# A change to a kernel

A Trainium2 kernel in Tile. Each change is traced through the code before it is run; then its result is given, and at the end why.

## The inputs

The reference program's inputs, by name, type and shape:

~~~text
x: float32 [4, 1024, 512]
cond_1024: float32 [4, 512]
mask_BxS_bf1: bool [4, 1024]
L0_cond_torus_dist: float32 [1, 1024, 1024]
L0_cond_ln1_g: float32 [512]
L0_cond_ln1_b: float32 [512]
L0_cond_Wqkv: float32 [512, 1536]
L0_cond_Wout: float32 [512, 512]
L0_cond_torus_scale: float32 [16]
L0_cond_ln2_g: float32 [512]
L0_cond_ln2_b: float32 [512]
L0_cond_W1: float32 [512, 2048]
L0_cond_b1: float32 [2048]
L0_cond_W2: float32 [2048, 512]
L0_cond_b2: float32 [512]
L0_cond_Wt: float32 [512, 1024]
L0_cond_bt: float32 [1024]
L1_cond_g1: float32 [512]
L1_cond_w_ada1: float32 [1024, 512]
L1_cond_b_ada1: float32 [1024]
L1_cond_w_qkv: float32 [1536, 512]
L1_cond_b_qkv: float32 [1536]
L1_cond_w_proj: float32 [512, 512]
L1_cond_b_proj: float32 [512]
L1_cond_g2: float32 [512]
L1_cond_w_ada2: float32 [1024, 512]
L1_cond_b_ada2: float32 [1024]
L1_cond_w_fc1: float32 [2048, 512]
L1_cond_b_fc1: float32 [2048]
L1_cond_w_fc2: float32 [512, 2048]
L1_cond_b_fc2: float32 [512]
~~~

## The kernel

This version passes the check below.

~~~python
from contextlib import ExitStack
import concourse.bass as bass
import concourse.tile as tile
from concourse import mybir
from concourse._compat import with_exitstack
from concourse.masks import make_identity
F32 = mybir.dt.float32
BF16 = mybir.dt.bfloat16
U8 = mybir.dt.uint8
AF = mybir.ActivationFunctionType
ALU = mybir.AluOpType
AX = mybir.AxisListType
PSUM = bass.MemoryType.PSUM
DRAM = bass.MemoryType.DRAM
P = 128
B, L, D, H, F = 4, 1024, 512, 16, 2048
HD = D // H
KT = D // P
FT = F // P
LT = L // P
NT = B * LT
NHG = D // P
HPG = H // NHG
QC = 256
NQ = QC // P
EPS = 1e-5
RMS_EPS = 1e-6
BIG = 1e30
MAGIC = 12582912.0
SCALE = float(HD) ** -0.5
@with_exitstack
def two_blocks(ctx: ExitStack, tc: tile.TileContext, a: dict, out: bass.AP):
    nc = tc.nc
    const = ctx.enter_context(tc.tile_pool(name="const", bufs=1))
    dram = ctx.enter_context(tc.tile_pool(name="dram", bufs=1, space=DRAM))
    def column(name, n):
        t = const.tile([P, n], F32, name=f"col_{name}")
        nc.scalar.dma_start(t, a[name].rearrange("(t p) -> p t", p=P))
        return t
    def row(pool, name, parts=P):
        v = a[name]
        t = pool.tile([parts, v.shape[0]], F32, name=f"row_{name}")
        nc.scalar.dma_start(t, v.partition_broadcast(parts))
        return t
    ident = const.tile([P, P], F32, name="ident")
    make_identity(nc, ident)
    identb = const.tile([P, P], BF16, name="identb")
    nc.vector.tensor_copy(identb, ident)
    ones = const.tile([P, P], F32, name="ones")
    nc.gpsimd.memset(ones, 1.0)
    eps_ln = const.tile([P, 1], F32, name="eps_ln")
    nc.gpsimd.memset(eps_ln, EPS)
    eps_rms = const.tile([P, 1], F32, name="eps_rms")
    nc.gpsimd.memset(eps_rms, RMS_EPS)
    g1c, b1c = column("L0_cond_ln1_g", KT), column("L0_cond_ln1_b", KT)
    g2c, b2c = column("L0_cond_ln2_g", KT), column("L0_cond_ln2_b", KT)
    btc = column("L0_cond_bt", 2 * KT)
    bf1c = column("L0_cond_b1", FT)
    tscale = row(const, "L0_cond_torus_scale")
    mod_a = const.tile([P, KT, B], F32, name="mod_a")
    mod_b = const.tile([P, KT, B], F32, name="mod_b")
    ada_rows = {
        n: [dram.tile([2, D], F32, name=f"ada{n}_{b}") for b in range(B)] for n in (1, 2)
    }
    x1 = [dram.tile([P, D], F32, name=f"x1_{t}") for t in range(NT)]
    def copy(i, o, x):
        if i % 2:
            nc.vector.tensor_copy(o, x)
        else:
            nc.scalar.copy(o, x)
    def norm_stats(small, xs):
        n = len(xs)
        mv = small.tile([P, n, 2], F32, name="mv")
        for i, x in enumerate(xs):
            st = small.tile([P, 6], F32, name="bnst")
            nc.vector.bn_stats(st, x)
            nc.vector.bn_aggr(mv[:, i, :], st)
        rstd = small.tile([P, n], F32, name="rstd")
        nc.scalar.activation(rstd, mv[:, :, 1], AF.Sqrt, bias=eps_ln)
        nc.vector.reciprocal(rstd, rstd)
        return mv, rstd
    def rms_stats(small, junk, xs):
        n = len(xs)
        rstd = small.tile([P, n], F32, name="rms")
        for i, x in enumerate(xs):
            sq = junk.tile([P, D], F32, name="sq")
            nc.scalar.activation(sq, x, AF.Square, accum_out=rstd[:, i : i + 1])
        nc.scalar.activation(rstd, rstd, AF.Sqrt, bias=eps_rms, scale=1.0 / D)
        nc.vector.reciprocal(rstd, rstd)
        return rstd
    def quantise(small, src, dst, wmean):
        n = src.shape[0]
        am = small.tile([n, 1], F32, name="am")
        nc.vector.tensor_reduce(am, src, AX.X, ALU.max, apply_absolute_value=True)
        nc.vector.tensor_scalar_max(am, am, EPS)
        s = small.tile([n, 1], F32, name="qs")
        nc.vector.reciprocal(s, am)
        nc.vector.tensor_scalar_mul(s, s, 127.0)
        nc.vector.tensor_scalar(src, src, s, MAGIC, ALU.mult, ALU.add)
        nc.gpsimd.tensor_scalar(dst, src, 1.0, -MAGIC, ALU.mult, ALU.add)
        deq = small.tile([n, 1], F32, name="deq")
        nc.vector.tensor_scalar(deq, am, wmean[:n], 1.0 / 127.0, ALU.mult, ALU.mult)
        return deq
    def ternary(stage, small, psum, name, dsts):
        src = a[name].rearrange("(t p) n -> p t n", p=P)
        kt, n = src.shape[1], src.shape[2]
        w = stage.tile([P, kt, n], F32, name="wstage", tag="wstage")
        part = small.tile([P, kt], F32, name=f"part_{name}")
        for t in range(kt):
            nc.sync.dma_start(w[:, t, :], src[:, t, :])
        for t in range(kt):
            nc.vector.tensor_reduce(
                part[:, t : t + 1], w[:, t, :], AX.X, ALU.add, apply_absolute_value=True
            )
        tot = psum.tile([P, kt], F32, name="mm", tag="mm")
        nc.tensor.matmul(tot, lhsT=ones, rhs=part, start=True, stop=True)
        mean = const.tile([P, 1], F32, name=f"mean_{name}")
        nc.vector.tensor_reduce(mean, tot, AX.X, ALU.add)
        nc.vector.tensor_scalar(mean, mean, 1.0 / (kt * P * n), EPS, ALU.mult, ALU.max)
        s = small.tile([P, 1], F32, name=f"ws_{name}")
        nc.vector.reciprocal(s, mean)
        for t in range(kt):
            nc.vector.tensor_scalar(w[:, t, :], w[:, t, :], s, 1.0, ALU.mult, ALU.min)
            nc.vector.tensor_scalar(w[:, t, :], w[:, t, :], -1.0, MAGIC, ALU.max, ALU.add)
            if t % 2:
                nc.gpsimd.tensor_scalar(dsts[t], w[:, t, :], 1.0, -MAGIC, ALU.mult, ALU.add)
            else:
                nc.scalar.activation(dsts[t], w[:, t, :], AF.Copy, bias=-MAGIC)
        return mean
    def attention(pools, b, qkv, softmax, o_tiles):
        small, pts, ots, ps_s, ps_mm, ps_acc = pools
        steps = [
            (hg, qc, j, qi)
            for hg in range(NHG)
            for qc in range(L // QC)
            for j in range(HPG)
            for qi in range(NQ)
        ]
        heads, sums, pt, acc, exps = {}, {}, {}, {}, {}
        def first(step):
            hg, qc, j, qi = step
            if hg not in heads:
                heads[hg] = qkv(hg)
            qT, kT, _ = heads[hg]
            if j == 0 and qi == 0:
                sums[hg, qc] = small.tile([P, NQ, HPG], F32, name="sums")
            rows = slice(j * HD, (j + 1) * HD)
            qt = qc * NQ + qi
            s = ps_s.tile([P, L], F32, name="scores", tag="s")
            for c in range(L // 512):
                nc.tensor.matmul(
                    s[:, bass.ts(c, 512)],
                    lhsT=qT[rows, bass.ts(qt, P)],
                    rhs=kT[rows, bass.ts(c, 512)],
                    start=True,
                    stop=True,
                )
            exps[step] = softmax(s, hg * HPG + j, qt, sums[hg, qc][:, qi, j : j + 1])
        def second(step):
            hg, qc, j, qi = step
            e = exps.pop(step)
            if qi == 0:
                pt[hg, qc, j] = pts.tile([P, LT, QC], F32, name="pt")
            p_t = pt[hg, qc, j]
            for half in range(2):
                tr = ps_mm.tile([P, LT // 2, P], F32, name="tr", tag="mm")
                for k in range(LT // 2):
                    nc.tensor.transpose(
                        tr[:, k, :], e[:, bass.ts(half * (LT // 2) + k, P)], ident
                    )
                nc.vector.tensor_scalar_max(
                    p_t[:, bass.ts(half, LT // 2), bass.ts(qi, P)], tr, 0.0
                )
            if qi < NQ - 1:
                return
            if j == 0:
                acc[hg, qc] = ps_acc.tile([P, QC], F32, name="acc", tag="acc")
            v = heads[hg][2]
            for k in range(LT):
                nc.tensor.matmul(
                    acc[hg, qc][j * HD : (j + 1) * HD, :],
                    lhsT=v[:, k, j * HD : (j + 1) * HD],
                    rhs=p_t[:, k, :],
                    start=(k == 0),
                    stop=(k == LT - 1),
                )
            del pt[hg, qc, j]
            if j < HPG - 1:
                return
            o_t = ots.tile([P, QC], F32, name="o_t")
            nc.scalar.copy(o_t, acc.pop((hg, qc)))
            r = sums.pop((hg, qc))
            nc.vector.reciprocal(r, r)
            nc.vector.tensor_scalar_max(r, r, 0.0)
            tr = ps_mm.tile([P, NQ, P], F32, name="tr_o", tag="mm")
            for q in range(NQ):
                nc.tensor.transpose(tr[:, q, :], o_t[:, bass.ts(q, P)], ident)
            for q in range(NQ):
                nc.vector.tensor_tensor(
                    o_tiles[qc * NQ + q][:, bass.ts(hg, P)].rearrange(
                        "p (j d) -> p j d", j=HPG
                    ),
                    tr[:, q, :].rearrange("p (j d) -> p j d", j=HPG),
                    r[:, q, :].unsqueeze(2).to_broadcast([P, HPG, HD]),
                    ALU.mult,
                )
        lag = 2
        for i in range(len(steps) + lag):
            if i < len(steps):
                first(steps[i])
            if i >= lag:
                second(steps[i - lag])
    with ExitStack() as st:
        wp = st.enter_context(tc.tile_pool(name="l0w", bufs=1))
        wqkv = wp.tile([P, KT, 3 * D], F32, name="wqkv")
        wout = wp.tile([P, KT, D], F32, name="wout")
        dist = wp.tile([P, LT, L], F32, name="dist")
        maskb = wp.tile([P, L], F32, name="maskb")
        xp = st.enter_context(tc.tile_pool(name="l0x", bufs=LT))
        def load_x(b):
            xs = []
            for t in range(LT):
                x = xp.tile([P, D], F32, name="x_in")
                nc.sync.dma_start(x, a["x"][b, bass.ts(t, P), :])
                xs.append(x)
            return xs
        with tc.tile_pool(name="ada", bufs=1) as ap, tc.tile_pool(
            name="ada_st", bufs=2
        ) as stage, tc.tile_pool(name="ada_ps", bufs=2, space=PSUM) as ps:
            gT = ap.tile([P, KT, B], F32, name="gT")
            nc.sync.dma_start(gT, a["condT"].rearrange("(t p) b -> p t b", p=P))
            c = ap.tile([B, D], F32, name="cond")
            nc.sync.dma_start(c, a["cond_1024"])
            wt = ap.tile([P, KT, 2 * D], F32, name="wt")
            nc.sync.dma_start(wt, a["L0_cond_Wt"].rearrange("(t p) n -> p t n", p=P))
            xs = load_x(0)
            nc.scalar.activation(gT, gT, AF.Gelu_apprx_tanh)
            tp_ps = ps.tile([P, 2 * KT, B], F32, name="tp_ps", tag="mm")
            for m in range(2 * KT):
                for k in range(KT):
                    nc.tensor.matmul(
                        tp_ps[:, m, :],
                        lhsT=wt[:, k, bass.ts(m, P)],
                        rhs=gT[:, k, :],
                        start=(k == 0),
                        stop=(k == KT - 1),
                    )
            tp = ap.tile([P, 2 * KT, B], F32, name="tp")
            nc.vector.tensor_tensor(
                tp, tp_ps, btc.unsqueeze(2).to_broadcast([P, 2 * KT, B]), ALU.add
            )
            for o, v in ((mod_a, g1c), (mod_b, b1c)):
                nc.vector.scalar_tensor_tensor(
                    o, tp[:, :KT, :], 1.0, v.unsqueeze(2).to_broadcast([P, KT, B]),
                    ALU.add, ALU.mult,
                )
            nc.vector.tensor_tensor(mod_b, mod_b, tp[:, KT:, :], ALU.add)
            cq = ap.tile([B, D], BF16, name="cq")
            one = ap.tile([P, 1], F32, name="one")
            nc.gpsimd.memset(one, 1.0)
            c_deq = quantise(ap, c, cq, one)
            cqT_ps = ps.tile([P, KT, B], BF16, name="cqT_ps", tag="mm")
            for k in range(KT):
                nc.tensor.transpose(cqT_ps[:, k, :], cq[:, bass.ts(k, P)], identb[:B, :B])
            cqT = ap.tile([P, KT, B], BF16, name="cqT")
            nc.vector.tensor_copy(cqT, cqT_ps)
            for n in (1, 2):
                wb = ap.tile([P, KT, 2 * D], BF16, name=f"wada{n}")
                name = f"L1_cond_w_ada{n}"
                mean = ternary(stage, ap, ps, name, [wb[:, k, :] for k in range(KT)])
                bias = row(ap, f"L1_cond_b_ada{n}", B)
                gain = row(ap, f"L1_cond_g{n}", B)
                deq = ap.tile([B, 1], F32, name=f"deq{n}")
                nc.vector.tensor_tensor(deq, c_deq, mean[:B], ALU.mult)
                emb = ap.tile([B, 2, D], F32, name=f"emb{n}")
                for half in range(2):
                    e_ps = ps.tile([B, D], F32, name="e_ps", tag="mm")
                    for k in range(KT):
                        nc.tensor.matmul(
                            e_ps,
                            lhsT=cqT[:, k, :],
                            rhs=wb[:, k, bass.ts(half, D)],
                            start=(k == 0),
                            stop=(k == KT - 1),
                        )
                    nc.vector.scalar_tensor_tensor(
                        emb[:, half, :], e_ps, deq, bias[:, bass.ts(half, D)],
                        ALU.mult, ALU.add,
                    )
                nc.vector.scalar_tensor_tensor(
                    emb[:, 0, :], emb[:, 0, :], 1.0, gain, ALU.add, ALU.mult
                )
                for b in range(B):
                    nc.sync.dma_start(ada_rows[n][b], emb[b : b + 1, :, :])
        for k in range(KT):
            nc.sync.dma_start(wqkv[:, k, :], a["L0_cond_Wqkv"][bass.ts(k, P), :])
        for t in range(LT):
            nc.sync.dma_start(dist[:, t, :], a["L0_cond_torus_dist"][0, bass.ts(t, P), :])
        nc.sync.dma_start(wout, a["L0_cond_Wout"].rearrange("(t p) n -> p t n", p=P))
        tmp = st.enter_context(tc.tile_pool(name="l0t", bufs=2))
        hp = st.enter_context(tc.tile_pool(name="l0h", bufs=1))
        qkvp = st.enter_context(tc.tile_pool(name="l0qkv", bufs=1))
        sp = st.enter_context(tc.tile_pool(name="l0s", bufs=4))
        pts = st.enter_context(tc.tile_pool(name="l0pt", bufs=2))
        op = st.enter_context(tc.tile_pool(name="l0o", bufs=LT))
        small = st.enter_context(tc.tile_pool(name="l0small", bufs=4))
        ps_s = st.enter_context(tc.tile_pool(name="l0ps_s", bufs=2, space=PSUM))
        ps_mm = st.enter_context(tc.tile_pool(name="l0ps_mm", bufs=3, space=PSUM))
        ps_acc = st.enter_context(tc.tile_pool(name="l0ps_acc", bufs=1, space=PSUM))
        for b in range(B):
            if b:
                xs = load_x(b)
            m8 = tmp.tile([P, L], U8, name="m8", bufs=1)
            nc.sync.dma_start(m8, a["mask"][b].partition_broadcast(P))
            nc.vector.tensor_scalar(maskb, m8, -BIG, BIG, ALU.mult, ALU.add)
            mv, rstd = norm_stats(small, xs)
            hT = hp.tile([P, KT, L], F32, name="hT")
            for half in range(2):
                xh = []
                for t in range(half * 4, half * 4 + 4):
                    x = tmp.tile([P, D], F32, name="xh", bufs=5)
                    nc.vector.tensor_scalar(
                        x, xs[t], mv[:, t, 0:1], rstd[:, t : t + 1], ALU.subtract, ALU.mult
                    )
                    xh.append(x)
                for k in range(KT):
                    tr = ps_mm.tile([P, 4, P], F32, name="tr_x", tag="mm")
                    for i in range(4):
                        nc.tensor.transpose(tr[:, i, :], xh[i][:, bass.ts(k, P)], ident)
                    nc.scalar.activation(
                        hT[:, k, bass.ts(half, 512)],
                        tr.rearrange("p t q -> p (t q)"),
                        AF.Identity,
                        scale=mod_a[:, k, b : b + 1],
                        bias=mod_b[:, k, b : b + 1],
                    )
            def qkv(hg):
                qT = qkvp.tile([P, L], F32, name="qT")
                kT = qkvp.tile([P, L], F32, name="kT")
                v = qkvp.tile([P, LT, P], F32, name="v", bufs=2)
                for half in range(2):
                    for n, o in ((0, qT), (1, kT)):
                        mm = ps_mm.tile([P, 512], F32, name="qk_ps", tag="mm")
                        for k in range(KT):
                            nc.tensor.matmul(
                                mm,
                                lhsT=wqkv[:, k, bass.ds(n * D + hg * P, P)],
                                rhs=hT[:, k, bass.ts(half, 512)],
                                start=(k == 0),
                                stop=(k == KT - 1),
                            )
                        if n == 0:
                            nc.scalar.mul(o[:, bass.ts(half, 512)], mm, -SCALE)
                        else:
                            nc.vector.tensor_copy(o[:, bass.ts(half, 512)], mm)
                    mm = ps_mm.tile([P, 4, P], F32, name="v_ps", tag="mm")
                    for i in range(4):
                        for k in range(KT):
                            nc.tensor.matmul(
                                mm[:, i, :],
                                lhsT=hT[:, k, bass.ts(half * 4 + i, P)],
                                rhs=wqkv[:, k, bass.ds(2 * D + hg * P, P)],
                                start=(k == 0),
                                stop=(k == KT - 1),
                            )
                    nc.scalar.copy(v[:, half * 4 : half * 4 + 4, :], mm)
                return qT, kT, v
            def softmax(s, h, qt, total):
                e = sp.tile([P, L], F32, name="e")
                nc.gpsimd.tensor_scalar(
                    e, dist[:, qt, :], tscale[:, h : h + 1], 1.0, ALU.mult, ALU.mult
                )
                nc.gpsimd.tensor_tensor(e, e, maskb, ALU.add)
                low = small.tile([P, 1], F32, name="low")
                nc.vector.tensor_tensor_reduce(
                    out=e, in0=s, in1=e, op0=ALU.add, op1=ALU.min, scale=1.0,
                    scalar=3.0e38, accum_out=low,
                )
                nc.scalar.activation(e, e, AF.Exp, bias=low, scale=-1.0, accum_out=total)
                return e
            o_tiles = [op.tile([P, D], F32, name="o") for _ in range(LT)]
            attention((small, pts, tmp, ps_s, ps_mm, ps_acc), b, qkv, softmax, o_tiles)
            for t in range(LT):
                tr = ps_mm.tile([P, KT, P], F32, name="tr_ot", tag="mm")
                for k in range(KT):
                    nc.tensor.transpose(tr[:, k, :], o_tiles[t][:, bass.ts(k, P)], ident)
                oT = tmp.tile([P, KT, P], F32, name="oT")
                copy(t, oT, tr)
                mm = ps_mm.tile([P, D], F32, name="out_ps", tag="mm")
                for k in range(KT):
                    nc.tensor.matmul(
                        mm, lhsT=oT[:, k, :], rhs=wout[:, k, :],
                        start=(k == 0), stop=(k == KT - 1),
                    )
                nc.vector.tensor_tensor(xs[t], mm, xs[t], ALU.add)
                nc.sync.dma_start(x1[b * LT + t], xs[t])
    xr_pool = ctx.enter_context(tc.tile_pool(name="xr", bufs=1))
    xr = [xr_pool.tile([P, D], F32, name=f"xr_{t}") for t in range(NT)]
    w1p = ctx.enter_context(tc.tile_pool(name="l1w", bufs=1))
    wq1 = w1p.tile([P, KT, NHG, 3 * P], BF16, name="wq1")
    wp1 = w1p.tile([P, KT, D], BF16, name="wp1")
    with ExitStack() as st:
        wp = st.enter_context(tc.tile_pool(name="f0w", bufs=1))
        w1 = wp.tile([P, KT, F], F32, name="w1")
        w2 = wp.tile([P, FT, D], F32, name="w2")
        hp = st.enter_context(tc.tile_pool(name="f0h", bufs=1))
        tmp = st.enter_context(tc.tile_pool(name="f0t", bufs=3))
        stage = st.enter_context(tc.tile_pool(name="f0st", bufs=1))
        small = st.enter_context(tc.tile_pool(name="f0small", bufs=2))
        ps_mm = st.enter_context(tc.tile_pool(name="f0ps", bufs=4, space=PSUM))
        ps_acc = st.enter_context(tc.tile_pool(name="f0ps_acc", bufs=1, space=PSUM))
        TB = 4
        b2r = row(wp, "L0_cond_b2")
        def norm(blk):
            xs = xr[blk * TB : blk * TB + TB]
            for i, x in enumerate(xs):
                nc.sync.dma_start(x, x1[blk * TB + i])
            mv, rstd = norm_stats(small, xs)
            xh = []
            for i in range(TB):
                x = tmp.tile([P, D], F32, name="xh", bufs=5)
                nc.vector.tensor_scalar(
                    x, xs[i], mv[:, i, 0:1], rstd[:, i : i + 1], ALU.subtract, ALU.mult
                )
                xh.append(x)
            return xh
        def turn(xh):
            hT = hp.tile([P, KT, TB * P], F32, name="hT")
            for k in range(KT):
                tr = ps_mm.tile([P, TB, P], F32, name="tr", tag="mm")
                for i in range(TB):
                    nc.tensor.transpose(tr[:, i, :], xh[i][:, bass.ts(k, P)], ident)
                nc.vector.tensor_scalar(
                    hT[:, k, :], tr.rearrange("p t q -> p (t q)"),
                    g2c[:, k : k + 1], b2c[:, k : k + 1], ALU.mult, ALU.add,
                )
            return hT
        def ffn(blk, hT):
            accs = [ps_acc.tile([P, D], F32, name=f"acc{i}") for i in range(TB)]
            hid = {}
            for f in range(FT + 1):
                if f < FT:
                    mm = ps_mm.tile([P, TB * P], F32, name="h_ps", tag="mm")
                    for k in range(KT):
                        nc.tensor.matmul(
                            mm, lhsT=w1[:, k, bass.ts(f, P)], rhs=hT[:, k, :],
                            start=(k == 0), stop=(k == KT - 1),
                        )
                    hid[f] = tmp.tile([P, TB * P], F32, name="hid")
                    nc.scalar.activation(
                        hid[f], mm, AF.Gelu_apprx_tanh, bias=bf1c[:, f : f + 1]
                    )
                if f:
                    g = hid.pop(f - 1)
                    for i in range(TB):
                        nc.tensor.matmul(
                            accs[i], lhsT=g[:, bass.ts(i, P)], rhs=w2[:, f - 1, :],
                            start=(f == 1), stop=(f == FT),
                        )
            for i in range(TB):
                x = xr[blk * TB + i]
                nc.vector.tensor_tensor(x, accs[i], x, ALU.add)
                nc.gpsimd.tensor_tensor(x, x, b2r, ALU.add)
        xh = norm(0)
        for k in range(KT):
            nc.sync.dma_start(w1[:, k, :], a["L0_cond_W1"][bass.ts(k, P), :])
        for f in range(0, FT, 4):
            nc.sync.dma_start(
                w2[:, f : f + 4, :],
                a["L0_cond_W2"][f * P : (f + 4) * P, :].rearrange("(t p) n -> p t n", p=P),
            )
        hT = turn(xh)
        nblk = NT // TB
        for blk in range(nblk):
            if blk + 1 < nblk:
                xh = norm(blk + 1)
            ffn(blk, hT)
            if blk + 1 < nblk:
                hT = turn(xh)
            if blk == 0:
                mean_q = ternary(
                    stage, small, ps_mm, "w_qkv",
                    [wq1[:, k].rearrange("p g n -> p (g n)") for k in range(KT)],
                )
            if blk == 1:
                mean_p = ternary(
                    stage, small, ps_mm, "w_proj", [wp1[:, k, :] for k in range(KT)]
                )
    def modulate(pool, x, rstd, rows):
        xn = pool.tile([P, D], F32, name="xn")
        nc.vector.scalar_tensor_tensor(xn, x, rstd, rows[:, 0, :], ALU.mult, ALU.mult)
        nc.gpsimd.tensor_tensor(xn, xn, rows[:, 1, :], ALU.add)
        return xn
    def ada_load(pool, n, b):
        t = pool.tile([P, 2, D], F32, name="ada")
        for i in range(2):
            nc.sync.dma_start(t[:, i, :], ada_rows[n][b][i].partition_broadcast(P))
        return t
    with ExitStack() as st:
        cp = st.enter_context(tc.tile_pool(name="a1c", bufs=1))
        bq = row(cp, "b_qkv")
        bp = row(cp, "L1_cond_b_proj")
        adap = st.enter_context(tc.tile_pool(name="a1ada", bufs=2))
        tmp = st.enter_context(tc.tile_pool(name="a1t", bufs=2))
        hp = st.enter_context(tc.tile_pool(name="a1h", bufs=1))
        qkvp = st.enter_context(tc.tile_pool(name="a1qkv", bufs=1))
        sp = st.enter_context(tc.tile_pool(name="a1s", bufs=3))
        pts = st.enter_context(tc.tile_pool(name="a1pt", bufs=2))
        op = st.enter_context(tc.tile_pool(name="a1o", bufs=LT))
        small = st.enter_context(tc.tile_pool(name="a1small", bufs=4))
        ps_s = st.enter_context(tc.tile_pool(name="a1ps_s", bufs=2, space=PSUM))
        ps_mm = st.enter_context(tc.tile_pool(name="a1ps_mm", bufs=3, space=PSUM))
        ps_acc = st.enter_context(tc.tile_pool(name="a1ps_acc", bufs=1, space=PSUM))
        def turn_bf16(i, q, dst):
            tr = ps_mm.tile([P, KT, P], BF16, name="tr_q", tag="mm")
            for k in range(KT):
                nc.tensor.transpose(tr[:, k, :], q[:, bass.ts(k, P)], identb)
            copy(i, dst, tr)
        for b in range(B):
            xs = xr[b * LT : (b + 1) * LT]
            rows = ada_load(adap, 1, b)
            rstd = rms_stats(small, tmp, xs)
            xqT = hp.tile([P, KT, L], BF16, name="xqT")
            deqs = []
            for t in range(LT):
                xn = modulate(tmp, xs[t], rstd[:, t : t + 1], rows)
                xq = tmp.tile([P, D], BF16, name="xq")
                with_deq = small.tile([P, 1], F32, name="deq_x", bufs=2 * LT)
                nc.vector.tensor_copy(with_deq, quantise(small, xn, xq, mean_q))
                deqs.append(with_deq)
                turn_bf16(t, xq, xqT[:, :, bass.ts(t, P)])
            def qkv(hg):
                qT = qkvp.tile([P, L], F32, name="qT")
                kT = qkvp.tile([P, L], F32, name="kT")
                v = qkvp.tile([P, LT, P], F32, name="v", bufs=2)
                cols = bq[:, bass.ts(hg, 3 * P)]
                for half in range(2):
                    tr = ps_s.tile([P, 2, 4, P], F32, name="tr_qk", tag="s")
                    for i in range(4):
                        t = half * 4 + i
                        mm = ps_mm.tile([P, 3 * P], F32, name="qkv_ps", tag="mm")
                        for k in range(KT):
                            nc.tensor.matmul(
                                mm, lhsT=xqT[:, k, bass.ts(t, P)], rhs=wq1[:, k, hg, :],
                                start=(k == 0), stop=(k == KT - 1),
                            )
                        qk = tmp.tile([P, 2 * P], F32, name="qk", bufs=3)
                        nc.vector.scalar_tensor_tensor(
                            qk, mm[:, : 2 * P], deqs[t], cols[:, : 2 * P], ALU.mult, ALU.add
                        )
                        nc.vector.scalar_tensor_tensor(
                            v[:, t, :], mm[:, 2 * P :], deqs[t], cols[:, 2 * P :],
                            ALU.mult, ALU.add,
                        )
                        for n in range(2):
                            nc.tensor.transpose(tr[:, n, i, :], qk[:, bass.ts(n, P)], ident)
                    nc.scalar.mul(
                        qT[:, bass.ts(half, 512)], tr[:, 0].rearrange("p t q -> p (t q)"), SCALE
                    )
                    nc.scalar.copy(
                        kT[:, bass.ts(half, 512)], tr[:, 1].rearrange("p t q -> p (t q)")
                    )
                return qT, kT, v
            def softmax(s, h, qt, total):
                e = sp.tile([P, L], F32, name="e")
                low = small.tile([P, 1], F32, name="low")
                nc.vector.tensor_reduce(low, s, AX.X, ALU.max, negate=True)
                nc.scalar.activation(e, s, AF.Exp, bias=low, accum_out=total)
                return e
            o_tiles = [op.tile([P, D], F32, name="o") for _ in range(LT)]
            attention((small, pts, tmp, ps_s, ps_mm, ps_acc), b, qkv, softmax, o_tiles)
            for t in range(LT):
                oq = tmp.tile([P, D], BF16, name="xq")
                deq = quantise(small, o_tiles[t], oq, mean_p)
                oqT = tmp.tile([P, KT, P], BF16, name="oqT")
                turn_bf16(t, oq, oqT)
                mm = ps_mm.tile([P, D], F32, name="out_ps", tag="mm")
                for k in range(KT):
                    nc.tensor.matmul(
                        mm, lhsT=oqT[:, k, :], rhs=wp1[:, k, :],
                        start=(k == 0), stop=(k == KT - 1),
                    )
                nc.vector.scalar_tensor_tensor(xs[t], mm, deq, xs[t], ALU.mult, ALU.add)
                nc.gpsimd.tensor_tensor(xs[t], xs[t], bp, ALU.add)
    with ExitStack() as st:
        wp = st.enter_context(tc.tile_pool(name="f1w", bufs=1))
        w1 = wp.tile([P, KT, F], BF16, name="wf1")
        w2 = wp.tile([P, FT, D], BF16, name="wf2")
        b1r = row(wp, "L1_cond_b_fc1")
        b2r = row(wp, "L1_cond_b_fc2")
        small = st.enter_context(tc.tile_pool(name="f1small", bufs=4))
        ps_mm = st.enter_context(tc.tile_pool(name="f1ps", bufs=4, space=PSUM))
        ps_tr = st.enter_context(tc.tile_pool(name="f1ps_tr", bufs=2, space=PSUM))
        ps_o = st.enter_context(tc.tile_pool(name="f1ps_o", bufs=2, space=PSUM))
        with tc.tile_pool(name="f1st", bufs=2) as stage:
            mean_1 = ternary(stage, small, ps_mm, "w_fc1", [w1[:, k, :] for k in range(KT)])
            mean_2 = ternary(stage, small, ps_mm, "w_fc2", [w2[:, k, :] for k in range(FT)])
        adap = st.enter_context(tc.tile_pool(name="f1ada", bufs=2))
        tmp = st.enter_context(tc.tile_pool(name="f1t", bufs=3))
        def head(t, rstd, rows):
            xn = modulate(tmp, xr[t], rstd, rows)
            xq = tmp.tile([P, D], BF16, name="xq")
            deq = quantise(small, xn, xq, mean_1)
            tr = ps_tr.tile([P, KT, P], BF16, name="tr_x", tag="tr")
            for k in range(KT):
                nc.tensor.transpose(tr[:, k, :], xq[:, bass.ts(k, P)], identb)
            xqT = tmp.tile([P, KT, P], BF16, name="xqT")
            nc.scalar.copy(xqT, tr)
            h = tmp.tile([P, F], F32, name="h")
            for c in range(F // 512):
                mm = ps_mm.tile([P, 512], F32, name="h_ps", tag="mm")
                for k in range(KT):
                    nc.tensor.matmul(
                        mm, lhsT=xqT[:, k, :], rhs=w1[:, k, bass.ts(c, 512)],
                        start=(k == 0), stop=(k == KT - 1),
                    )
                hc = h[:, bass.ts(c, 512)]
                nc.vector.scalar_tensor_tensor(
                    hc, mm, deq, b1r[:, bass.ts(c, 512)], ALU.mult, ALU.add
                )
                nc.scalar.activation(hc, hc, AF.Gelu)
            hq = tmp.tile([P, F], BF16, name="hq")
            return hq, quantise(small, h, hq, mean_2)
        def tail(t, hq, deq):
            hqT = tmp.tile([P, FT, P], BF16, name="hqT")
            for half in range(2):
                tr = ps_tr.tile([P, FT // 2, P], BF16, name="tr_h", tag="tr")
                for k in range(FT // 2):
                    nc.tensor.transpose(
                        tr[:, k, :], hq[:, bass.ts(half * (FT // 2) + k, P)], identb
                    )
                nc.scalar.copy(hqT[:, bass.ts(half, FT // 2), :], tr)
            mm = ps_o.tile([P, D], F32, name="o_ps", tag="o")
            for k in range(FT):
                nc.tensor.matmul(
                    mm, lhsT=hqT[:, k, :], rhs=w2[:, k, :],
                    start=(k == 0), stop=(k == FT - 1),
                )
            x = xr[t]
            nc.vector.scalar_tensor_tensor(x, mm, deq, x, ALU.mult, ALU.add)
            nc.gpsimd.tensor_tensor(x, x, b2r, ALU.add)
            nc.sync.dma_start(out[t // LT, bass.ts(t % LT, P), :], x)
        before = None
        for b in range(B):
            rows = ada_load(adap, 2, b)
            rstd = rms_stats(small, tmp, xr[b * LT : (b + 1) * LT])
            for t in range(LT):
                now = (b * LT + t, *head(b * LT + t, rstd[:, t : t + 1], rows))
                if before is not None:
                    tail(*before)
                before = now
        tail(*before)
_PLAIN = [
    "x", "cond_1024", "L0_cond_torus_dist", "L0_cond_ln1_g", "L0_cond_ln1_b", "L0_cond_Wqkv",
    "L0_cond_Wout", "L0_cond_torus_scale", "L0_cond_ln2_g", "L0_cond_ln2_b", "L0_cond_W1",
    "L0_cond_b1", "L0_cond_W2", "L0_cond_b2", "L0_cond_Wt", "L0_cond_bt", "L1_cond_g1",
    "L1_cond_b_ada1", "L1_cond_b_proj", "L1_cond_g2", "L1_cond_b_ada2", "L1_cond_b_fc1",
    "L1_cond_b_fc2",
]
def kernel(**inputs):
    import numpy as _np
    import concourse.bacc as _bacc
    from concourse.bass_utils import run_bass_kernel_spmd as _run
    given = {k: _np.asarray(v) for k, v in inputs.items()}
    host = {k: given[k] for k in _PLAIN}
    host["condT"] = given["cond_1024"].T
    host["mask"] = given["mask_BxS_bf1"].view(_np.uint8)
    host["L1_cond_w_ada1"] = given["L1_cond_w_ada1"].T
    host["L1_cond_w_ada2"] = given["L1_cond_w_ada2"].T
    host["w_qkv"] = (
        given["L1_cond_w_qkv"].reshape(3, NHG, P, D).transpose(3, 1, 0, 2).reshape(D, 3 * D)
    )
    host["b_qkv"] = given["L1_cond_b_qkv"].reshape(3, NHG, P).transpose(1, 0, 2).reshape(3 * D)
    host["w_proj"] = given["L1_cond_w_proj"].T
    host["w_fc1"] = given["L1_cond_w_fc1"].T
    host["w_fc2"] = given["L1_cond_w_fc2"].T
    nc = _bacc.Bacc("TRN2", target_bir_lowering=False, num_devices=1)
    arrays, args = {}, {}
    for name, v in host.items():
        v = _np.ascontiguousarray(v)
        arrays[f"in_{name}_dram"] = v
        args[name] = nc.dram_tensor(
            f"in_{name}_dram", v.shape, mybir.dt.from_np(v.dtype), kind="ExternalInput"
        ).ap()
    out = nc.dram_tensor("out_0_dram", (B, L, D), F32, kind="ExternalOutput").ap()
    with tile.TileContext(nc) as tc:
        two_blocks(tc, args, out)
    r = _run(nc, [arrays], core_ids=[0])
    return r.results[0]["out_0_dram"]
~~~

## The check

Each version is built for the chip and then run in the instruction-level simulator with its race detector on. The run must end, and the outputs must be finite and agree with the reference within bounds. A version can fail by a data race, a semaphore race, a deadlock, NaN or inf, wrong values, a read of memory that it has not written, or a refusal by the build. The simulator fills memory that was never written with NaN and refuses most reads of bytes that still belong to an earlier tile. Tile gives a tile its slot at its first write; tiles of one tag take their slots in the order in which the code first writes them, while other ready work may be reordered; a deadlock over slots is found when the kernel is built.

## Change 1, to the kernel above

~~~diff
--- before.py
+++ after.py
@@ -88,7 +88,7 @@
         nc.scalar.activation(rstd, rstd, AF.Sqrt, bias=eps_rms, scale=1.0 / D)
         nc.vector.reciprocal(rstd, rstd)
         return rstd
-    def quantise(small, src, dst, wmean):
+    def quantise(small, src, dst, wmean, keep=1):
         n = src.shape[0]
         am = small.tile([n, 1], F32, name="am")
         nc.vector.tensor_reduce(am, src, AX.X, ALU.max, apply_absolute_value=True)
@@ -98,7 +98,7 @@
         nc.vector.tensor_scalar_mul(s, s, 127.0)
         nc.vector.tensor_scalar(src, src, s, MAGIC, ALU.mult, ALU.add)
         nc.gpsimd.tensor_scalar(dst, src, 1.0, -MAGIC, ALU.mult, ALU.add)
-        deq = small.tile([n, 1], F32, name="deq")
+        deq = small.tile([n, 1], F32, name="deq", tag=f"deq_x{keep}", bufs=keep * small.bufs)
         nc.vector.tensor_scalar(deq, am, wmean[:n], 1.0 / 127.0, ALU.mult, ALU.mult)
         return deq
     def ternary(stage, small, psum, name, dsts):
@@ -525,9 +525,7 @@
             for t in range(LT):
                 xn = modulate(tmp, xs[t], rstd[:, t : t + 1], rows)
                 xq = tmp.tile([P, D], BF16, name="xq")
-                with_deq = small.tile([P, 1], F32, name="deq_x", bufs=2 * LT)
-                nc.vector.tensor_copy(with_deq, quantise(small, xn, xq, mean_q))
-                deqs.append(with_deq)
+                deqs.append(quantise(small, xn, xq, mean_q, keep=4))
                 turn_bf16(t, xq, xqT[:, :, bass.ts(t, P)])
             def qkv(hg):
                 qT = qkvp.tile([P, L], F32, name="qT")
~~~

### Trace

1. The diff, hunk by hunk.
 - Hunk 1: `quantise` gains a parameter `keep=1`.
 - Hunk 2: `deq` gets `tag=f"deq_x{keep}"` and `bufs=keep * small.bufs`. Shape [n, 1] F32 and name stay.
 - Hunk 3: in the layer-1 attention, the [P, 1] tile `deq_x` with `bufs=2 * LT` and the `tensor_copy` into it go away. `deqs` now holds the tile that `quantise(..., keep=4)` returns.

 No PSUM tile, DRAM tensor or explicit semaphore is touched.

2. Which calls reach the changed line?
 - `quantise(ap, c, cq, one)`: pool "ada", `bufs=1`, tag `deq_x1`, 1 slot.
 - `quantise(small, xn, xq, mean_q, keep=4)`: pool "a1small", `bufs=4`, tag `deq_x4`, 4 * 4 = 16 slots.
 - `quantise(small, o_tiles[t], oq, mean_p)`: same pool, tag `deq_x1`, 4 slots.
 - `quantise(small, xn, xq, mean_1)` and `quantise(small, h, hq, mean_2)`: pool "f1small", `bufs=4`, tag `deq_x1`, 4 slots shared by both.

 The counts come from the pool's own `bufs`. The name `small` inside `quantise` is the parameter, so the "ada" call reads `ap`'s value of 1. Whether the pool object exposes `bufs` is not printed; nothing printed contradicts it.

3. Pool "ada": can `deq_x1` share a slot with another tile? The other names there include `deq1` and `deq2` from `name=f"deq{n}"`, and neither equals `deq_x1`. One tile is written, by the `tensor_scalar` in `quantise`, on partitions 0..3. It is read by `nc.vector.tensor_tensor(deq, c_deq, mean[:B], ALU.mult)` for n = 1 and n = 2. No second tile of that tag is written, so one slot is enough.

4. Layer-1 attention: are 16 slots enough for values that live through a batch?
 - b=0, t=0..7 writes slots 0..7. They are read in `qkv(hg)` as `deqs[t]`, for hg = 0, 1, 2, 3. The last read is in hg=3, half=1, t=7.
 - b=1 writes slots 8..15 and waits for nothing from b=0.
 - b=2, t=0 takes slot 0 again. It waits for b=0's readers, all coded before b=1's `attention`. Those readers do not depend on b=2.
 - b=3 takes slots 8..15 after b=1's readers, in the same way.

 The removed tile had 2 * LT = 16 slots as well. Eight live values fit, so there is no slot cycle.

5. Could the o-projection calls consume those slots? They use `keep=1`, hence the tag `deq_x1`, separate from `deq_x4`. There t = 0..7 rotates over 4 slots. Each value is read once, by `nc.vector.scalar_tensor_tensor(xs[t], mm, deq, xs[t], ALU.mult, ALU.add)` in the same iteration. Slot 0 at t=4 waits on the reader of t=0, coded earlier. This closes.

6. The removed copy: does any reader now see something that changes later? `deq` is computed from `am` and `wmean` into its own tile. `am` rotates over 4 slots, but after `nc.vector.tensor_scalar(deq, am, wmean[:n], ...)` nobody needs it. At t=4 the new `am` waits for the `deq` computation of t=0. Nothing writes `deq` in place afterwards, so the value equals the former copy bit for bit.

7. Is the new direct read ordered? Writer and readers are both Vector instructions. The Trainium skill's Vector engine page warns that DRAIN does not make a [P, 1] result safe as the next instruction's scalar operand without a semaphore. Here every access is to a Tile-tracked tile outside any critical section, so the write-to-read dependency gets its wait, and the race is closed. The operand is [128, 1] F32 in SBUF, starts at partition 0, and has the same shape and dtype as the removed `deq_x` tile.

8. Final FFN: one `head` makes two `deq_x1` tiles, and `tail` runs one trip late.
 - `head(0)`: slots 0 and 1, with slot 1 kept for `tail(0)`.
 - `head(1)`: slots 2 and 3, then `tail(0)` reads slot 1.
 - `head(2)`: slot 0, whose reader is in `head(0)`, then a free slot; the readers of `head(1)`'s first tile and `tail(0)` are coded before.
 - `head(31)`: tiles 62 and 63; `tail(29)`, which reads tile 59, is coded before. `tail(30)` then reads tile 61 and the final `tail(31)` reads tile 63.

 No write waits on a reader coded after it.

9. Space: "a1small" held 4 slots of `deq` plus 16 of `deq_x`, and now holds 4 plus 16. The other pools keep their counts of 1 and 4, so growth is zero.

10. Weighing. The riskiest new access is the read of `deqs[t]` in hg=3 while later batches allocate from the same tag. It is closed by `bufs=keep * small.bufs` = 16 and by the separate tag for `keep=1`. The remaining doubt is the unprinted pool attribute `bufs`, which would stop the build if missing. The forecast is that this version passes with unchanged values.

Verdict before the run: it passes the check (chance of passing: 94 in 100).

### Result

The version passed the check.

## Why change 1 passed

A near version deadlocked:

~~~text
DeadlockException: Deadlock detected!
Tile deq1_263 (needed by I-264, InstTensorTensor from kernel.py::274) is waiting for a slot of tag 'deq1' (without tag= or offset=, a tile's tag is its name) of pool 'ada' (bufs=1); all of that tag's slots are held by deq_220.
Tile mm_294 (needed by I-295, InstMatmult from kernel.py::116) is waiting for a slot of tag 'mm' (without tag= or offset=, a tile's tag is its name) of pool 'ada_ps' (bufs=2); all of that tag's slots are held by e_ps_266, e_ps_272.
[cut]
~~~

From that version to this one:

~~~diff
--- before.py
+++ after.py
@@ -99,5 +99,5 @@
         nc.vector.tensor_scalar(src, src, s, MAGIC, ALU.mult, ALU.add)
         nc.gpsimd.tensor_scalar(dst, src, 1.0, -MAGIC, ALU.mult, ALU.add)
-        deq = small.tile([n, 1], F32, name="deq", tag=f"deq{keep}", bufs=keep * small.bufs)
+        deq = small.tile([n, 1], F32, name="deq", tag=f"deq_x{keep}", bufs=keep * small.bufs)
         nc.vector.tensor_scalar(deq, am, wmean[:n], 1.0 / 127.0, ALU.mult, ALU.mult)
         return deq
~~~

The weakest place is pool "ada", with `bufs=1`. The code's slot rule is that a tile without `tag=` or `offset=` uses its name as tag, which the message also states. `quantise(ap, c, cq, one)` returns `c_deq` there, and the loop then makes `deq = ap.tile([B, 1], F32, name=f"deq{n}")`, whose tags are `deq1` and `deq2`.

The near version wrote `tag=f"deq{keep}"`. With `keep=1` that is `deq1`, so `c_deq` (deq_220) and the n=1 tile (deq1_263) shared one slot. I-264, InstTensorTensor, is `nc.vector.tensor_tensor(deq, c_deq, mean[:B], ALU.mult)`: it needs the slot for its output while it still reads `c_deq`, which n=2 reads again. The slot can never be freed.

The `mm` line follows from it: e_ps_266 and e_ps_272 hold both slots because their readers take `deq` as scalar, so the matmul I-295 gets none.

`tag=f"deq_x{keep}"` gives `deq_x1`, which no other tile in "ada" carries. In "a1small", `deq_x4` has 4 * 4 = 16 slots for 8 values per batch, apart from `deq_x1` of the projection.

The trace in hindsight. The forecast was right. Step 3 decided it: it compared `deq_x1` with the `deq1` and `deq2` of `name=f"deq{n}"`, the collision the near version ran into. Steps 4 and 5 close the other real risk, 8 live values in 16 slots and a separate tag for `keep=1`. Recounted, head(31) takes tiles 62 and 63, as step 8 has it. Step 10 names the hg=3 read as riskiest, though the near run shows the tag name was the narrower place. Step 2 rested on the unprinted pool attribute `bufs`; the successful build settles that doubt. The chip's ordering of the direct [P, 1] read is not run.

To carry over. When a shared helper gains an explicit or formatted `tag=`, list the default tags (names, formatted ones included) in each pool that is passed to it, above all where `bufs=1` and the helper's result is still read when a like-named tile is first written.
